# A change to a kernel

A Trainium2 kernel in raw Bass. Each change is traced through the code before it is run; then its result is given, and at the end why.

## The inputs

The reference program's inputs, by name, type and shape:

~~~text
x: float32 [8, 64, 256, 256]
L0_conv_weight_real: float32 [64, 64, 32, 32]
L0_conv_weight_imag: float32 [64, 64, 32, 32]
L1_conv_weight: float32 [64, 16, 3, 3]
L1_conv_bias: float32 [64]
L2_conv_kernel: float32 [7, 7]
L3_conv_w_in: float32 [384, 64]
L3_conv_w_dw: float32 [384, 1, 3, 3]
L3_conv_fft_filter: float32 [384, 1, 1, 8, 5]
L3_conv_w_out: float32 [64, 192]
~~~

## The kernel

This version passes the check below. Parts that the changes do not touch are left out, as marked.

~~~python
import numpy as np
import concourse.bass as bass
from concourse import mybir
from contextlib import ExitStack
FP32 = mybir.dt.float32
ALU = mybir.AluOpType
ACT = mybir.ActivationFunctionType
C, H, W = 64, 256, 256
P = 128
GROUPS = 32
MODES = 32
EPS = 1e-5
BANK = 512
CT = 8
# ... lines 15 to 23 left out
    def sbuf(self, name, shape):
        return self.stack.enter_context(self.nc.sbuf_tensor(f"{self.name}_{name}", shape, FP32))
    def psum(self, name, shape):
        return self.stack.enter_context(self.nc.psum_tensor(f"{self.name}_{name}", shape, FP32))
    def sem(self, name):
        return self.stack.enter_context(self.nc.semaphore(f"{self.name}_{name}"))
    def block(self):
        return self.stack.enter_context(self.nc.Block())
def finish_statistics(nc, name, moments, n, averager, stores, weights_dram=None):
    weighted = weights_dram is not None
    parts = weights_dram.shape[1] if weighted else 1
# ... lines 35 to 43 left out
        result = s.sbuf("result", [P, n, 2])
# ... lines 45 to 54 left out
        step = s.sem("step")
# ... lines 56 to 59 left out
        stored = s.sem("stored")
# ... lines 61 to 124 left out
        src = result[0:1, :, :].rearrange("p (b g) k -> p b g k", b=B)
        dst = stats_dram.rearrange("b (g t) k -> t b g k", t=2)
        return [(dst[t:t + 1, b, :, :], src[:, b, :, :]) for t in range(2) for b in range(B)]
    return stores
def spectral_forward(nc, x, consts, moments, modes_in, B):
    K2 = 2 * MODES
    NX = 4
    with Stage(nc, "fwd") as s:
# ... lines 133 to 136 left out
        stats = [s.sbuf(f"stats{i}", [P, CT // 2, 2, 6]) for i in range(2)]
        image_moments = s.sbuf("image_moments", [P, GROUPS, 2])
        rows_ps = [s.psum(f"rows_ps{i}", [P, 2, CT, K2]) for i in range(2)]
        QN = 4
        KQ = MODES // QN
        modes_ps = [s.psum(f"modes_ps{i}", [C, KQ, K2]) for i in range(QN)]
        consts_loaded = s.sem("consts_loaded")
# ... lines 144 to 149 left out
        may_aggregate = s.sem("may_aggregate")
        aggregated = s.sem("aggregated")
# ... lines 152 to 156 left out
            def load(b, t):
                for half in range(2):
                    src = x[b, t * CT:(t + 1) * CT, half * P:(half + 1) * P, :].rearrange("c h w -> h c w")
                    sp.dma_start(x_tile[t % NX][:, half, :, :], src).then_inc(x_loaded[t % NX], 16)
# ... lines 161 to 235 left out
def spectral_mix(nc, w_real, w_imag, stats_dram, modes_in, modes_out, B):
# ... lines 237 to 239 left out
    NB = MC // MB
    with Stage(nc, "mix") as s:
        norm = s.sbuf("norm", [P, B, 2])
        scale = s.sbuf("scale", [P, 2, B])
        shift = s.sbuf("shift", [P, B])
# ... lines 245 to 250 left out
        step = s.sem("step")
# ... lines 252 to 333 left out
def spectral_inverse(nc, x, y, consts, modes_out, moments, B):
    K2 = 2 * MODES
    with Stage(nc, "inv") as s:
# ... lines 337 to 340 left out
        rows = [s.sbuf(f"rows{i}", [P, CT, W]) for i in range(2)]
        stats = [s.sbuf(f"stats{i}", [P, CT // 2, 2, 6]) for i in range(2)]
        image_moments = s.sbuf("image_moments", [P, GROUPS, 2])
        HT = CT // 2
        rows_ps = [s.psum(f"rows_ps{i}", [K2, HT, W]) for i in range(2)]
        y_ps = [s.psum(f"y_ps{i}", [P, 2, W]) for i in range(4)]
        consts_loaded = s.sem("consts_loaded")
# ... lines 348 to 356 left out
        measured = s.sem("measured")
        may_aggregate = s.sem("may_aggregate")
        aggregated = s.sem("aggregated")
        cleared = s.sem("cleared")
# ... lines 361 to 365 left out
        def _(sp):
            sp.dma_start(g_cols[:, :], consts["g_cols"]).then_inc(consts_loaded, 16)
            sp.dma_start(g_rows[:, :, :], consts["g_rows"]).then_inc(consts_loaded, 16)
            def two_images(pair, first=False):
                for i in range(2):
                    sp.wait_ge(modes_used, pair * 2 + i + 1)
                    for top in range(2):
                        for part in range(2):
                            src = modes_out.rearrange("(r b) (x y) o -> r b y x o", r=2, y=MODES)
                            sp.dma_start(modes[i][top * MODES:(top + 1) * MODES, part, :, :],
                                         src[part ^ top, pair * 2 + i]).then_inc(modes_loaded[i], 16)
                    for t in range(NT):
                        n = (i * NT + t) % 4
                        if not first or i * NT + t >= 4:
                            sp.wait_ge(y_stored[n], pair * (32 * NT // 2) + 32 * ((i * NT + t) // 4))
# ... lines 381 to 388 left out
        def _(pool):
            with pool.Fori(0, B // 2) as pair:
                for m in range(2 * NT):
                    i, t = divmod(m, NT)
                    pool.wait_ge(measured, pair * (2 * NT) + m + 1)
                    nc.gpsimd.sem_inc(may_store, 1)
# ... lines 395 to 400 left out
        def _(pe):
            nc.tensor.sem_inc(modes_used, 2)
            pe.wait_ge(consts_loaded, 32)
            pe.wait_ge(cleared, 1)
            with pe.Fori(0, B // 2) as pair:
                for m in range(2 * NT):
                    i, t = divmod(m, NT)
                    if t == 0:
                        pe.wait_ge(modes_ready, pair * 2 + i + 1)
                    for part in range(2):
                        pe.wait_ge(rows_ready, pair * (4 * NT) + 2 * m + part + 1)
# ... lines 412 to 417 left out
                    if t == NT - 1:
                        pe.wait_ge(rows_done, pair * (4 * NT) + 2 * m + 2)
                        nc.tensor.sem_inc(modes_used, 1)
                    for part in range(2):
                        pe.wait_ge(rows_ready, pair * (4 * NT) + 2 * m + part + 3)
                        for j in range(HT // 2):
                            for half in range(2):
                                u = part * HT + j * 2 + half
                                pe.wait_ge(y_added, pair * (16 * NT) + 8 * m + u + 1)
                                c0 = part * HT + 2 * j
# ... lines 428 to 431 left out
        def _(act):
            nc.scalar.sem_inc(rows_ready, 2)
            with act.Fori(0, B // 2) as pair:
                for m in range(2 * NT):
                    i, t = divmod(m, NT)
                    if t == 0:
                        act.wait_ge(modes_loaded[i], pair * 64 + 64)
                        nc.scalar.activation(modes[i][MODES:K2, 1, :, :], modes[i][MODES:K2, 1, :, :],
                                             ACT.Copy, scale=-1.0).then_inc(modes_ready, 1)
                    for part in range(2):
                        act.wait_ge(rows_done, pair * (4 * NT) + 2 * m + part + 1)
# ... lines 443 to 445 left out
        def _(dve):
# ... lines 447 to 449 left out
            last.then_inc(cleared, 1)
            nc.vector.sem_inc(y_added, 4)
            mo = moments[:, :, :].rearrange("p (b i g) k -> p b i g k", b=B // 2, i=2)
            with dve.Fori(0, B // 2) as pair:
                for m in range(2 * NT):
                    i, t = divmod(m, NT)
                    n = m % 4
                    dve.wait_ge(x_loaded[n], pair * (32 * NT // 2) + 32 * (m // 4) + 32)
                    for j in range(CT // 2):
                        for half in range(2):
                            u = 2 * j + half
                            here = x_tile[n][:, half, 2 * j:2 * j + 2, :]
                            dve.wait_ge(y_done, pair * (16 * NT) + 8 * m + u + 1)
                            nc.vector.tensor_tensor(here, y_ps[u % 4][:, :, :], here, ALU.add).then_inc(y_added, 1)
                            if u >= 1:
                                pj, ph = divmod(u - 1, 2)
                                dve.wait_ge(y_added, pair * (16 * NT) + 8 * m + u + 4)
                                nc.vector.bn_stats(stats[m % 2][:, pj, ph, :],
                                                   x_tile[n][:, ph, 2 * pj:2 * pj + 2, :])
                    dve.wait_ge(y_added, pair * (16 * NT) + 8 * m + 8 + 4)
                    nc.vector.bn_stats(stats[m % 2][:, CT // 2 - 1, 1, :],
                                       x_tile[n][:, 1, CT - 2:CT, :]).then_inc(measured, 1)
                    dve.wait_ge(measured, pair * (2 * NT) + m + 1)
                    nc.vector.sem_inc(may_aggregate, 1)
                    for j in range(CT // 2):
                        last = nc.vector.bn_aggr(image_moments[:, t * CT // 2 + j, :], stats[m % 2][:, j, :, :])
                    if t == NT - 1:
                        last.then_inc(aggregated, 1)
                        dve.wait_ge(aggregated, pair * 2 + i + 1)
                        nc.vector.tensor_copy(mo[:, pair, i, :, :], image_moments[:, :, :])
def constants():
    k = np.arange(MODES)
    h = np.arange(H)
    ang = 2 * np.pi * np.outer(h, k) / H
    root = np.sqrt(float(H))
    cos, sin = np.cos(ang) / root, np.sin(ang) / root
    double = np.where(k == 0, 1.0, 2.0)
    f_rows = np.concatenate([cos, -sin], 1).reshape(2, P, 2 * MODES).transpose(1, 0, 2)
    f_cols = np.stack([np.concatenate([cos, -sin], 1), np.concatenate([sin, cos], 1)], 1)
    f_cols = f_cols.reshape(2, P, 2, 2 * MODES).transpose(1, 0, 2, 3)
    g_cols = np.concatenate([(cos * double).T, -(sin * double).T], 0)
    g_rows = np.concatenate([cos.T, -sin.T], 0).reshape(2 * MODES, 2, P)
    zeros = P - 2 * MODES
    g_cols = np.pad(g_cols, ((0, zeros), (0, 0)))
    g_rows = np.pad(g_rows, ((0, zeros), (0, 0), (0, 0)))
    out = {"f_rows": f_rows, "f_cols": f_cols, "g_cols": g_cols, "g_rows": g_rows,
           "average_all": np.full((P, P), 1.0 / P)}
    return {n: np.ascontiguousarray(v, dtype=np.float32) for n, v in out.items()}
# ... lines 498 to 651 stand in the diff
                nc.gpsimd.memset(normed[i][:, :, :], 0.0).then_inc(cleared, 1)
        @block.scalar
# ... lines 654 to 744 stand in the diff
KR = KS // 2
def half_layout_stores(stats_dram, B):
    def stores(result):
        pairs = []
        for q in range(2):
            src = result[64 * q:64 * q + 1, :, :].rearrange("p (b t d) k -> p b t d k", b=B, d=2)
            dst = stats_dram.rearrange("b (t q d e) k -> q e b t d k", q=2, d=2, e=2)
            pairs += [(dst[q:q + 1, e, b, :, :, :], src[:, b, :, :, :]) for e in range(2) for b in range(B)]
        return pairs
    return stores
def depthwise_mish(nc, x, y, consts, kernel_all, kernel_halo, stats_dram, moments, B):
    NS = 4
    NV = H // 64
    HB = 64
    TAPS_LOADED = 16 * 2 * KS * 2
    TILES = 4
    CAP = float(np.exp(20.0))
    with Stage(nc, "dw") as s:
        x_tile = [s.sbuf(f"x{i}", [P, NV, 4, W]) for i in range(NS)]
        norm = [s.sbuf(f"norm{i}", [P, 4, 2]) for i in range(NS)]
        padded = [s.sbuf(f"padded{i}", [P, NV, 4, W + 2 * KR]) for i in range(2)]
        edge = [s.sbuf(f"edge{i}", [P, NV, 4, W]) for i in range(2)]
        band = s.sbuf("band", [P, KS, HB])
        band_edge = s.sbuf("band_edge", [P, HB])
# ... lines 769 to 773 left out
        stats = s.sbuf("stats", [P, 2, NV, 6])
        image_moments = s.sbuf("image_moments", [P, 2 * NT, 2])
        ps = [s.psum(f"ps{v}", [P, 2, 2, W]) for v in range(NV)]
        consts_loaded = s.sem("consts_loaded")
        cleared = s.sem("cleared")
        bands_ready = s.sem("bands_ready")
        step = s.sem("step")
# ... lines 781 to 785 left out
        may_multiply = s.sem("may_multiply")
        may_gate = s.sem("may_gate")
        may_aggregate = s.sem("may_aggregate")
# ... lines 789 to 796 left out
        measured = s.sem("measured")
        aggregated = s.sem("aggregated")
# ... lines 799 to 810 left out
        def _(sp):
            for dst, src in ((k_all[:, :], kernel_all), (place[:, :, :], consts["place"]),
                             (place_halo[:, :, :], consts["place_halo"]), (k_halo[:, :], kernel_halo)):
                sp.dma_start(dst, src).then_inc(consts_loaded, 16)
            def load(b, t, first=False):
                n = t % NS
                if not first:
                    sp.wait_ge(y_stored[n], b * (YL * NT // NS) + YL * (t // NS))
                for q in range(2):
                    hp = slice(HB * q, HB * q + HB)
                    for v in range(NV):
                        sp.dma_start(x_tile[n][hp, v, :, :], set_of(x, b, t, q, v)).then_inc(x_loaded[n], 16)
                    c0 = t * CT + 4 * q
                    sp.dma_start(norm[n][hp, :, :], stats_dram[b, c0:c0 + 4, :].partition_broadcast(HB)
                                 ).then_inc(x_loaded[n], 16)
            AHEAD = NS - 1
            for t in range(AHEAD):
                load(0, t, True)
            def image(b, first, last):
                for t in range(NT):
                    sp.wait_ge(summed, (b * NT + t + 1) * NV + NV)
                    for q in range(2):
                        for v in range(NV):
                            sp.dma_start(set_of(y, b, t, q, v), x_tile[t % NS][HB * q:HB * q + HB, v, :, :]
                                         ).then_inc(y_stored[t % NS], 16)
                    nt = t + AHEAD
                    if nt < NT:
                        load(b, nt, first and nt < NS)
                    elif not last:
                        load(b + 1, nt - NT)
# ... lines 841 to 844 left out
        def _(pool):
            for i in range(2):
                nc.gpsimd.memset(padded[i][:, :, :, :], 0.0)
                nc.gpsimd.memset(edge[i][:, :, :, :], 0.0).then_inc(cleared, 1)
            pool.wait_ge(cleared, 2)
            with pool.Fori(0, B) as b:
                for t in range(NT):
                    i = t % 2
                    pool.wait_ge(normalised, b * NT + t + 1)
                    nc.gpsimd.sem_inc(may_copy, 1)
                    for q in range(2):
                        for kw in range(KS):
                            p0 = HB * q + KR * kw
# ... lines 858 to 865 left out
        def _(act):
            act.wait_ge(cleared, 2)
            def normalise(b, t):
                i, n = t % 2, t % NS
                act.wait_ge(x_loaded[n], b * (XL * NT // NS) + XL * (t // NS) + XL)
                act.wait_ge(conv_done, (b * NT + t + 1) * (NV * TILES))
                nc.scalar.sem_inc(may_normalise, 1)
                nc.scalar.activation(padded[i][:, :, 0:2, KR:KR + W], x_tile[n][:, :, 0:2, :],
                                     ACT.Identity, scale=norm[n][:, 0, 0:1], bias=norm[n][:, 0, 1:2])
                for q in range(2):
                    own, other = slice(HB * q, HB * q + HB), slice(HB - HB * q, P - HB * q)
# ... lines 877 to 880 left out
            def image(b, first, last):
                for t in range(NT):
                    if t < NT - 1:
                        normalise(b, t + 1)
                    elif not last:
                        normalise(b + 1, 0)
                    for h in range(2):
                        for v in range(2 * h, 2 * h + 2):
                            at = (b * NT + t) * NV + v
                            act.wait_ge(conv_done, (at + 1) * TILES + 2 * NV * TILES)
                            act.wait_ge(summed, at + 1)
                            nc.scalar.sem_inc(may_gate, 1)
                            nc.scalar.activation(gate[h][:, v % 2, :, :], ps[v][:, :, :, :].rearrange("p d c w -> p (d c) w"),
                                                 ACT.Exp).then_inc(exp_ready, 1)
                        half = (b * NT + t) * 2 + h
                        act.wait_ge(cap_ready, 2 * half + 2)
                        nc.scalar.activation(gate[h][:, :, :, :], gate[h][:, :, :, :], ACT.Ln, bias=1.0).then_inc(log_ready, 1)
                        act.wait_ge(log_ready, half + 1)
                        nc.scalar.activation(gate[h][:, :, :, :], gate[h][:, :, :, :], ACT.Tanh).then_inc(tanh_ready, 1)
            images(act, image)
        @block.tensor
        def _(pe):
            nc.tensor.sem_inc(conv_done, 2 * NV * TILES)
            pe.wait_ge(bands_ready, 1)
            with pe.Fori(0, B) as b:
                for t in range(NT):
# ... lines 907 to 909 left out
                    for v in range(NV):
                        pe.wait_ge(product_ready, (b * NT + t) * NV + v + 1)
                        nc.tensor.sem_inc(may_multiply, 1)
                        for kw in range(KS + 1):
                            for q in range(2):
                                for d in range(2):
                                    rows = slice(HB * q, HB * q + HB)
                                    out = HB * (q if d == 0 else 1 - q)
                                    dst = ps[v][out:out + HB, d, :, :]
# ... lines 919 to 980 left out
    src, dst = (np.arange(P) % 64)[:, None], np.arange(64)[None, :]
# ... lines 982 to 984 left out
        for kw in range(KS):
# ... lines 986 to 996 left out
    for first in (0, 32, 64, 96):
        k_halo[first:first + KR * KS] = np.repeat(turned.T, KR, axis=0)
    return np.ascontiguousarray(k_all), k_halo
PATCH = 8
CIN = 384
def patch_filter_block(nc, x, y, consts, w_in, w_dw, filt, w_out, stats_dram, B):
    S = H // PATCH
    NB = 4
    HW_ = W // 2
    PX = PATCH * PATCH
    NJ = 4
    CTS = CIN // P
    PTS = CTS - 1
    TAPS = 9
    CHAIN = TAPS - 1
    HR = PATCH // 2
    NX = 2
    with Stage(nc, "l3") as s:
        x_in = [s.sbuf(f"x_in{i}", [P, PATCH, HW_]) for i in range(NX)]
        x_res = s.sbuf("x_res", [P, PATCH // 2, W])
        normed = s.sbuf("normed", [P, 2 * NJ * 2, PATCH, PATCH])
# ... lines 1018 to 1024 left out
        norm = s.sbuf("norm", [P, B, 2])
# ... lines 1026 to 1040 left out
        consts_loaded = s.sem("consts_loaded")
# ... lines 1042 to 1046 left out
        normed_ready = s.sem("normed_ready")
# ... lines 1048 to 1077 left out
            def image(b, first, last):
                def ahead(q, i, lead):
                    if isinstance(q, int) and q + lead >= S:
                        return None if last else (b + 1, q + lead - S, (i + lead) % NB)
                    return b, q + lead, (i + lead) % NB
                def strip(q, i):
                    before = None if first and isinstance(q, int) and q == 0 else (b, q - 1, (i - 1) % NB)
                    step(before, (b, q, i), ahead(q, i, 2), ahead(q, i, 3))
                if first:
                    for i in range(NB):
                        strip(i, i)
                with eng.Fori(1 if first else 0, S // NB - 1) as j:
                    for i in range(NB):
                        strip(j * NB + i, i)
                for i in range(NB):
                    strip(S - NB + i, i)
                if last:
                    step((b, S - 1, NB - 1), None, None, None)
# ... lines 1096 to 1133 left out
            def store(b, q):
                for e in range(2):
                    sp.dma_start(rows_of(y, b, q, e), x_res[e * C:(e + 1) * C, :, :]).then_inc(y_stored, 16)
# ... lines 1137 to 1159 left out
            def image(b, last):
                tail = 2 * NB
                with sp.Fori(0, (S - tail) // NB) as j:
                    for i in range(NB):
                        step(b, j * NB + i, i, last)
                for q in range(S - tail, S):
                    step(b, q, q % NB, last)
# ... lines 1167 to 1327 left out
        def _(act):
# ... lines 1329 to 1400 left out
            def base(strip, h):
# ... lines 1402 to 1407 left out
                nc.scalar.activation(acc[h][:, :, :], grid[i][:, PTS, h * HR + kh:h * HR + kh + HR, kw:kw + W], ACT.Identity,
                                     scale=w_dw_s[:, PTS, TAPS - 1:TAPS], bias=zero[:, 0, :]).then_inc(base_ready, 1)
# ... lines 1410 to 1421 left out
            def step(ended, conv, made, begun):
# ... lines 1423 to 1455 left out
        def _(dve):
            dve.wait_ge(consts_loaded, 16 * NCONSTS)
# ... lines 1458 to 1465 left out
            def scale(strip, k):
# ... lines 1467 to 1472 left out
            def gate(strip, ct):
                q, i = number(strip), strip[2]
                for a in range(2):
                    here = gated[i % 2][ct][:, a, :, :]
# ... lines 1477 to 1479 left out
            def tap(strip, h, t):
                a, i = number(strip), strip[2]
                kh, kw = divmod(t, 3)
                if t == 0:
                    dve.wait_ge(base_ready, 2 * a + h + 1)
                else:
                    dve.wait_ge(chain, (2 * a + h) * CHAIN + t)
                nc.vector.scalar_tensor_tensor(acc[h][:, :, :], grid[i][:, PTS, h * HR + kh:h * HR + kh + HR, kw:kw + W],
                                               w_dw_s[:, PTS, t:t + 1], acc[h][:, :, :], ALU.mult, ALU.add
                                               ).then_inc(chain, 1)
# ... lines 1490 to 1495 left out
            def add_x(strip):
# ... lines 1497 to 1499 left out
                nc.vector.sem_inc(may_start, 1)
                nc.vector.tensor_tensor(x_res[:, :, :], ps_conv[:, :, 0, :], x_res[:, :, :], ALU.add
                                        ).then_inc(y_ready, 1)
            def step(ended, conv, made, begun):
# ... lines 1504 to 1530 left out
def patch_constants():
# ... lines 1532 to 1534 left out
    for kx, ky in [(kx, ky) for ky in range(n // 2 + 1) for kx in range(n)]:
        own = ky in (0, n // 2)
# ... lines 1537 to 1554 left out
def projection_layouts(w_in, w_dw, filt, w_out):
# ... lines 1556 to 1559 left out
    first = np.tile(w_out.T[0:P].reshape(4, 32, C).transpose(1, 0, 2), (4, 1, 1))
    w_out = np.concatenate([first, np.tile(w_out.T[P:CIN // 2], (2, 1))[:, None, :]], 1)
    return w_in, w_dw, filt, np.ascontiguousarray(w_out)
def build(nc, B, x, w_real, w_imag, dil_taps, dil_bias, kernel_all, kernel_halo, w_in, w_dw, filt, w_out, consts, y):
# ... lines 1564 to 1567 left out
    stats = [scratch(f"norm{i}", [B, C, 2]) for i in range(4)]
    modes_mixed = scratch("modes_mixed", [2 * B, MODES * MODES, C])
    with Stage(nc, "layer0a") as s:
        moments = s.sbuf("moments", [P, B * GROUPS, 2])
        modes_in = s.sbuf("modes_in", [P, MODES, MODES, 2 * B])
        spectral_forward(nc, x, consts, moments, modes_in, B)
        finish_statistics(nc, "norm0", moments, B * GROUPS, consts["average_all"], row_layout_stores(stats[0], B))
        spectral_mix(nc, w_real, w_imag, stats[0], modes_in, modes_mixed, B)
    with Stage(nc, "layer0b") as s:
        moments = s.sbuf("moments", [P, B * GROUPS, 2])
        spectral_inverse(nc, x, x1, consts, modes_mixed, moments, B)
        finish_statistics(nc, "norm1", moments, B * GROUPS, consts["average_all"], row_layout_stores(stats[1], B))
    with Stage(nc, "layer1") as s:
        moments = s.sbuf("moments", [P, NPARTS, B * len(DILATIONS), 2])
        dilated_conv(nc, x1, x2, dil_taps, dil_bias, stats[1], consts["slot_masks"], moments, B)
        finish_statistics(nc, "norm2", moments, B * len(DILATIONS), consts["sum_pairs"],
                          channel_layout_stores(stats[2], B), consts["part_weights"])
    with Stage(nc, "layer2") as s:
        moments = s.sbuf("moments", [P, B * 2 * NT, 2])
        depthwise_mish(nc, x2, x3, consts, kernel_all, kernel_halo, stats[2], moments, B)
        finish_statistics(nc, "norm3", moments, B * 2 * NT, consts["average_halves"], half_layout_stores(stats[3], B))
    patch_filter_block(nc, x3, y, consts, w_in, w_dw, filt, w_out, stats[3], B)
def kernel(x, L0_conv_weight_real, L0_conv_weight_imag, L1_conv_weight, L1_conv_bias, L2_conv_kernel,
           L3_conv_w_in, L3_conv_w_dw, L3_conv_fft_filter, L3_conv_w_out):
    import concourse.bacc as bacc
    from concourse.bass_utils import run_bass_kernel_spmd
    B = x.shape[0]
    consts = {**constants(), **dilated_constants(), **mish_constants(), **patch_constants()}
# ... lines 1596 to 1605 stand in the diff
    arrays = {f"in_{k}": np.ascontiguousarray(v) for k, v in arrays.items()}
    tables = {f"const_{k}": v for k, v in consts.items()}
    nc = bacc.Bacc("TRN2", target_bir_lowering=False, num_devices=1)
    def declare(name, a):
        return nc.dram_tensor(name, a.shape, mybir.dt.from_np(a.dtype), kind="ExternalInput").ap()
    ins = {k[3:]: declare(k, v) for k, v in arrays.items()}
    const_aps = {k[6:]: declare(k, v) for k, v in tables.items()}
    y = nc.dram_tensor("out_y", [B, C, H, W], FP32, kind="ExternalOutput").ap()
    build(nc, B, consts=const_aps, y=y, **ins)
    r = run_bass_kernel_spmd(nc, [{**arrays, **tables}], core_ids=[0])
    return r.results[0]["out_y"]
~~~

## The check

Each version is built for the chip and then run in the instruction-level simulator with its race detector on. The run must end, and the outputs must be finite and agree with the reference within bounds. A version can fail by a data race, a semaphore race, a deadlock, NaN or inf, wrong values, a read of memory that it has not written, or a refusal by the build. The simulator fills memory that was never written with NaN and refuses most reads of bytes that still belong to an earlier tile.

## Change 1, to the kernel above

~~~diff
--- before.py
+++ after.py
@@ -498,154 +498,157 @@
 DILATIONS = (1, 6, 12, 18)
 GROUP = C // len(DILATIONS)
 SLOTS = P // GROUP
-RUN = SLOTS - 2
 MARGIN = max(DILATIONS)
-def dilated_rows(d):
-    columns = []
-    for k in range(-(-H // (RUN * d))):
-        for f in range(d):
-            row = k * RUN * d + f - d
-            inside = [s for s in range(SLOTS) if 0 <= row + s * d < H]
-            if inside[-1] > 0:
-                columns.append((inside[0], inside[-1]))
-    return columns
-def dilated_parts(d):
-    parts = []
-    for i, (_, last) in enumerate(dilated_rows(d)):
-        last = min(last, RUN)
-        if parts and parts[-1][2] == last:
-            parts[-1][1] = i + 1
-        else:
-            parts.append([i, i + 1, last])
-    return parts
 NPARTS = 3
+def dilated_layouts(weight, bias):
+    NG = len(DILATIONS)
+    slot, channel = slot_channel()
+    w = weight.reshape(NG, GROUP, GROUP, 3, 3)
+    taps = np.zeros((P, NG, 3, P), weight.dtype)
+    for kh in range(3):
+        at = (slot[:, None] - slot[None, :] + 1 - kh) % SLOTS == 0
+        p_in, p_out = np.nonzero(at)
+        taps[p_in, :, :, p_out] = w[:, channel[p_out], channel[p_in], kh, :].transpose(1, 0, 2)
+    return taps, bias.reshape(NG, GROUP).T[channel]
+def slot_channel():
+    p = np.arange(P)
+    return p // 32 * 2 + p % 2, p % 32 // 2
+def dilated_blocks(d):
+    whole = H // (SLOTS * d)
+    runs = [(0, whole * d, SLOTS - 1)]
+    left = H - whole * SLOTS * d
+    if left:
+        last, more = divmod(left, d)
+        if more:
+            runs.append((whole * d, whole * d + more, last))
+        runs.append((whole * d + more, (whole + 1) * d, last - 1))
+    return runs
 def channel_layout_stores(stats_dram, B):
     def stores(result):
-        src = result[0:GROUP, :, :].rearrange("c (b q) k -> c b q k", b=B)
+        src = result[0:2 * GROUP:2, :, :].rearrange("c (b q) k -> c b q k", b=B)
         dst = stats_dram.rearrange("b (q c) k -> c b q k", c=GROUP)
         return [(dst[:, b, :, :], src[:, b, :, :]) for b in range(B)]
     return stores
 def dilated_conv(nc, x, y, taps_dram, bias_dram, stats_dram, slot_masks, moments, B):
     NG = len(DILATIONS)
-    NX = 3
+    NX = 2
     PAIR = BANK // W
-    LARGEST = 24
-    rows = [dilated_rows(d) for d in DILATIONS]
-    chunks = []
-    for g, d in enumerate(DILATIONS):
-        n = len(rows[g])
-        size = LARGEST // d * d if d > 1 else PAIR * (-(-n // (2 * PAIR)))
-        chunks += [(g, c, min(c + size, n)) for c in range(0, n, size)]
-    NC = len(chunks)
-    assert NC % NX == 0
-    items = [[(g, c, min(c + PAIR, c1)) for c in range(c0, c1, PAIR)] for g, c0, c1 in chunks]
-    ends = [sum(len(i) for i in items[:n + 1]) for n in range(NC)]
-    NI = ends[-1]
-    def pieces(c, output):
-        g, c0, c1 = chunks[c]
+    NPS = 7
+    runs = [dilated_blocks(d) for d in DILATIONS]
+    columns = [r[-1][1] for r in runs]
+    LARGEST = max(columns)
+    items = [n // PAIR for n in columns]
+    NI = sum(items)
+    first_item = [sum(items[:g]) for g in range(NG)]
+    split = [24, 18]
+    assert all(split[g % NX] % d == 0 for g, d in enumerate(DILATIONS))
+    parts = [[(0, split[g % NX] // d), (split[g % NX] // d, columns[g] // d)] for g, d in enumerate(DILATIONS)]
+    NK = max(len(r) for r in runs)
+    def transfers(dram, tile, b, g, part):
         d = DILATIONS[g]
-        found = []
-        for s in (range(1, RUN + 1) if output else range(SLOTS)):
-            for k in range(c0 // d, -(-c1 // d)):
-                n = sum(a <= s <= z for a, z in rows[g][k * d:(k + 1) * d])
-                if n:
-                    first = k * RUN * d + (s - 1) * d
-                    before = found[-1] if found else None
-                    if (before and before[0] == s and before[3] == n == d
-                            and (d == 1 or before[4] + (before[2] + 1) * RUN * d <= H)):
-                        before[2] += 1
-                    else:
-                        found.append([s, k * d - c0, 1, n, first])
-        return found
-    loads = [pieces(c, False) for c in range(NC)]
-    stores = [pieces(c, True) for c in range(NC)]
-    def finished(dmas, b, c):
-        own = [16 * len(dmas[m]) for m in range(c % NX, NC, NX)]
-        return b * sum(own) + sum(own[:c // NX + 1])
-    kinds = [sorted(set(rows[g])) for g in range(NG)]
-    assert all((0, SLOTS - 1) in kinds[g] for g in range(NG))
-    NK = max(len(k) for k in kinds)
+        k0, k1 = parts[g][part]
+        whole = min(k1, H // (SLOTS * d))
+        for slot in range(SLOTS):
+            p0 = 32 * (slot // 2) + slot % 2
+            mine = tile[p0:p0 + 31:2, :, :]
+            v = dram[b, g * GROUP:(g + 1) * GROUP, :, :]
+            if whole > k0 and d == 1:
+                yield v[:, k0 * SLOTS + slot:(whole - 1) * SLOTS + slot + 1:SLOTS, :], mine[:, k0:whole, :]
+            elif whole > k0:
+                rows = v[:, k0 * SLOTS * d:whole * SLOTS * d, :].rearrange("c (k s r) w -> s c k (r w)", s=SLOTS, r=d)
+                yield rows[slot], mine[:, k0 * d:whole * d, :].rearrange("c (k r) w -> c k (r w)", r=d)
+            if k1 > whole:
+                first = whole * SLOTS * d + slot * d
+                n = min(d, H - first)
+                if n > 0:
+                    yield v[:, first:first + n, :], mine[:, whole * d:whole * d + n, :]
+    def count(g, part):
+        d = DILATIONS[g]
+        k0, k1 = parts[g][part]
+        whole = min(k1, H // (SLOTS * d))
+        tail = sum(H > (whole * SLOTS + slot) * d for slot in range(SLOTS)) if k1 > whole else 0
+        return (SLOTS if whole > k0 else 0) + tail
+    def landed(b, g, part):
+        own = [16 * count(m, part) for m in range(g % NX, NG, NX)]
+        return b * sum(own) + sum(own[:g // NX + 1])
     with Stage(nc, "dil") as s:
         raw = [s.sbuf(f"raw{i}", [P, LARGEST, W]) for i in range(NX)]
         normed = [s.sbuf(f"normed{i}", [P, LARGEST, W + 2 * MARGIN]) for i in range(NX)]
         taps = s.sbuf("taps", [P, NG, 3, P])
         bias = s.sbuf("bias", [P, NG])
-        masks = s.sbuf("masks", [P, SLOTS, SLOTS])
+        masks = s.sbuf("masks", [P, SLOTS])
         norm = s.sbuf("norm", [P, B, NG, 2])
         norm_of = s.sbuf("norm_of", [P, NG, NK, B, 2])
-        stats = s.sbuf("stats", [P, max(ends), 6])
+        stats = s.sbuf("stats", [P, NI, 6])
         image_moments = s.sbuf("image_moments", [P, NPARTS, NG, 2])
-        ps = [s.psum(f"ps{i}", [P, PAIR, W]) for i in range(8)]
+        ps = [s.psum(f"ps{i}", [P, PAIR, W]) for i in range(NPS)]
         cleared = s.sem("cleared")
         consts_loaded = s.sem("consts_loaded")
         kinds_ready = s.sem("kinds_ready")
-        loaded = [s.sem(f"loaded{i}") for i in range(NX)]
-        stored = [s.sem(f"stored{i}") for i in range(NX)]
+        loaded = [[s.sem(f"loaded{i}{part}") for part in range(2)] for i in range(NX)]
+        stored = [[s.sem(f"stored{i}{part}") for part in range(2)] for i in range(NX)]
         may_normalise = s.sem("may_normalise")
         normed_ready = s.sem("normed_ready")
+        may_multiply = s.sem("may_multiply")
+        upper_done = s.sem("upper_done")
         item_done = s.sem("item_done")
         item_added = s.sem("item_added")
-        out_ready = s.sem("out_ready")
+        measured = s.sem("measured")
         may_aggregate = s.sem("may_aggregate")
         aggregated = s.sem("aggregated")
         block = s.block()
-        def transfers(dram, b, c, dmas):
-            g = chunks[c][0]
-            step = RUN * DILATIONS[g]
-            for slot, at, blocks, n, first in dmas[c]:
-                v = dram[b, g * GROUP:(g + 1) * GROUP, :, :]
-                tile = raw[c % NX][slot * GROUP:(slot + 1) * GROUP, at:at + blocks * n, :]
-                if n == 1:
-                    yield v[:, first:first + (blocks - 1) * step + 1:step, :], tile
-                elif blocks == 1:
-                    yield v[:, first:first + n, :], tile
-                else:
-                    v = v[:, first:first + blocks * step, :].rearrange("c (k r) w -> c k r w", r=step)
-                    yield v[:, :, 0:n, :], tile.rearrange("c (k r) w -> c k r w", r=n)
+        LAG = 2
+        def group_of(m):
+            return max(g for g in range(NG) if first_item[g] <= m)
+        UPPER, DONE = [0], [0]
+        for m in range(NI):
+            g = group_of(m)
+            d, c0 = DILATIONS[g], (m - first_item[g]) * PAIR
+            UPPER.append(UPPER[-1] + 4 - (c0 >= columns[g] - d))
+            DONE.append(DONE[-1] + 4 - (c0 + PAIR <= d))
+        NORMS = sum(len(r) for r in runs)
+        def norms_before(g, n):
+            return sum(len(r) for r in runs[:g]) + n
+        def last_item(g, part):
+            return first_item[g] + -(-parts[g][part][1] * DILATIONS[g] // PAIR)
         @block.sync
         def _(sp):
-            sp.wait_ge(cleared, 2 * NX + 1)
-            for s_out in range(1, RUN + 1):
-                for kh in range(3):
-                    s_in = s_out + kh - 1
-                    sp.dma_start(taps[s_in * GROUP:(s_in + 1) * GROUP, :, :, s_out * GROUP:(s_out + 1) * GROUP],
-                                 taps_dram[:, :, 3 * kh:3 * kh + 3, :]).then_inc(consts_loaded, 16)
+            sp.wait_ge(cleared, 2 * NX)
+            sp.dma_start(taps[:, :, :, :], taps_dram).then_inc(consts_loaded, 16)
+            sp.dma_start(bias[:, :], bias_dram).then_inc(consts_loaded, 16)
+            sp.dma_start(masks[:, :], slot_masks).then_inc(consts_loaded, 16)
             for slot in range(SLOTS):
-                mine = slice(slot * GROUP, (slot + 1) * GROUP)
-                sp.dma_start(bias[mine, :], bias_dram).then_inc(consts_loaded, 16)
-                sp.dma_start(norm[mine, :, :, :], stats_dram.rearrange("b (g c) k -> c b g k", c=GROUP)
+                p0 = 32 * (slot // 2) + slot % 2
+                sp.dma_start(norm[p0:p0 + 31:2, :, :, :], stats_dram.rearrange("b (g c) k -> c b g k", c=GROUP)
                              ).then_inc(consts_loaded, 16)
-            sp.dma_start(masks[:, :, :], slot_masks).then_inc(consts_loaded, 16)
-            def load(b, c):
-                for src, dst in transfers(x, b, c, loads):
-                    sp.dma_start(dst, src).then_inc(loaded[c % NX], 16)
-            def store(b, c):
-                for dst, src in transfers(y, b, c, stores):
-                    sp.dma_start(dst, src).then_inc(stored[c % NX], 16)
-            AHEAD = NX - 1
-            for c in range(AHEAD):
-                load(0, c)
-            def image(b, first, last):
-                for c in range(NC):
-                    sp.wait_ge(out_ready, b * NC + c + 1)
-                    store(b, c)
-                    if c + AHEAD < NC or not last:
-                        if c > 0:
-                            sp.wait_ge(stored[(c - 1) % NX], finished(stores, b, c - 1))
-                        elif not first:
-                            sp.wait_ge(stored[NX - 1], finished(stores, b - 1, NC - 1))
-                        if c + AHEAD < NC:
-                            load(b, c + AHEAD)
-                        else:
-                            load(b + 1, c + AHEAD - NC)
-            image(0, True, B == 1)
-            if B > 2:
-                with sp.Fori(1, B - 1) as b:
-                    image(b, False, False)
+            def load(b, g, part):
+                for src, dst in transfers(x, raw[g % NX], b, g, part):
+                    sp.dma_start(dst, src).then_inc(loaded[g % NX][part], 16)
+            def store(b, g, part):
+                for dst, src in transfers(y, raw[g % NX], b, g, part):
+                    sp.dma_start(dst, src).then_inc(stored[g % NX][part], 16)
+            for g in range(NX):
+                for part in range(2):
+                    load(0, g, part)
+            def image(b, last):
+                for g in range(NG):
+                    for part in range(2):
+                        sp.wait_ge(measured, b * NI + last_item(g, part))
+                        store(b, g, part)
+                        ahead = g + NX
+                        if ahead < NG or not last:
+                            sp.wait_ge(stored[g % NX][part], landed(b, g, part))
+                            if ahead < NG:
+                                load(b, ahead, part)
+                            else:
+                                load(b + 1, ahead - NG, part)
             if B > 1:
-                image(B - 1, False, True)
-            for n in range(NX):
-                sp.wait_ge(stored[n], finished(stores, B - 1, NC - NX + n))
+                with sp.Fori(0, B - 1) as b:
+                    image(b, False)
+            image(B - 1, True)
+            for g in range(NG - NX, NG):
+                for part in range(2):
+                    sp.wait_ge(stored[g % NX][part], landed(B - 1, g, part))
         @block.gpsimd
         def _(pool):
             for i in range(NX):
@@ -654,91 +657,100 @@
         def _(act):
             act.wait_ge(kinds_ready, 1)
             with act.Fori(0, B) as b:
-                for c, (g, c0, c1) in enumerate(chunks):
-                    i = c % NX
-                    act.wait_ge(loaded[i], finished(loads, b, c))
-                    act.wait_ge(item_done, b * NI + (ends[c - NX] + NI if c >= NX else ends[c - NX]))
+                for g in range(NG):
+                    i = g % NX
+                    for part in range(2):
+                        act.wait_ge(loaded[i][part], landed(b, g, part))
+                    before = (g - NX) % NG
+                    end = first_item[before] + items[before] + (NI if g >= NX else 0)
+                    act.wait_ge(item_done, b * DONE[NI] + (DONE[end] if g < NX else DONE[NI] + DONE[end - NI]))
                     nc.scalar.sem_inc(may_normalise, 1)
-                    j = c0
-                    while j < c1:
-                        end = j
-                        while end < c1 and rows[g][end] == rows[g][j]:
-                            end += 1
-                        scale = norm_of[:, g, kinds[g].index(rows[g][j]), b, :]
-                        last = nc.scalar.activation(normed[i][:, j - c0:end - c0, MARGIN:MARGIN + W],
-                                                    raw[i][:, j - c0:end - c0, :], ACT.Identity,
-                                                    scale=scale[:, 0:1], bias=scale[:, 1:2])
-                        j = end
-                    last.then_inc(normed_ready, 1)
+                    for n, (j0, j1, last) in enumerate(runs[g]):
+                        scale = norm_of[:, g, n, b, :]
+                        nc.scalar.activation(normed[i][:, j0:j1, MARGIN:MARGIN + W], raw[i][:, j0:j1, :], ACT.Identity,
+                                             scale=scale[:, 0:1], bias=scale[:, 1:2]).then_inc(normed_ready, 1)
         @block.tensor
         def _(pe):
-            nc.tensor.sem_inc(item_done, NI)
-            pe.wait_ge(consts_loaded, 16 * (RUN * 3 + SLOTS * 2 + 1))
+            nc.tensor.sem_inc(item_done, DONE[NI])
+            pe.wait_ge(consts_loaded, 16 * (3 + SLOTS))
+            def tap(m, h, j, kw):
+                g = group_of(m)
+                d, n = DILATIONS[g], columns[g]
+                c0 = (m - first_item[g]) * PAIR
+                shift = d if (h, j) == (0, 3) else -d if (h, j) == (1, 0) else 0
+                col = MARGIN + (kw - 1) * d
+                a0, a1 = max(c0, -shift), min(c0 + PAIR, n - shift)
+                if a0 >= a1:
+                    return
+                alone = d > 1 and (j == 0 and c0 < d or j == 3 and c0 >= n - d)
+                edge = max(a0, min(a1, n - d)) if h == 1 and j == 3 and not alone else a1
+                for f0, f1 in ((a0, edge), (edge, a1)):
+                    if f0 < f1:
+                        last = nc.tensor.matmul(
+                            ps[m % NPS][32 * j:32 * j + 32, f0 - c0:f1 - c0, :],
+                            taps[64 * h:64 * h + 64, g, kw, 32 * j:32 * j + 32],
+                            normed[g % NX][64 * h:64 * h + 64, f0 + shift:f1 + shift, col:col + W],
+                            start=(kw == 0 and (h == 0 or alone)), stop=(kw == 2 and f1 == a1 and (h == 1 or alone)))
+                if kw == 2:
+                    last.then_inc(item_done if h else upper_done, 1)
             with pe.Fori(0, B) as b:
-                m = 0
-                for c, (g, c0, _) in enumerate(chunks):
-                    d = DILATIONS[g]
-                    pe.wait_ge(normed_ready, b * NC + c + 1)
-                    for _, j0, j1 in items[c]:
-                        if m == 0:
-                            pe.wait_ge(item_added, b * NI + 1)
-                        elif m >= 8:
-                            pe.wait_ge(item_added, b * NI + (m - 8 + 1) + 1)
-                        for kw in range(3):
-                            col = MARGIN + (kw - 1) * d
-                            last = nc.tensor.matmul(ps[m % 8][:, 0:j1 - j0, :], taps[:, g, kw, :],
-                                                    normed[c % NX][:, j0 - c0:j1 - c0, col:col + W],
-                                                    start=(kw == 0), stop=(kw == 2))
-                        last.then_inc(item_done, 1)
-                        m += 1
+                for step in range(NI + LAG):
+                    m, late = step, step - LAG
+                    if m < NI:
+                        g = group_of(m)
+                        if m == first_item[g]:
+                            pe.wait_ge(normed_ready, b * NORMS + norms_before(g, len(runs[g])))
+                        pe.wait_ge(item_added, b * NI + m + 1)
+                    if late >= 0:
+                        pe.wait_ge(upper_done, b * UPPER[NI] + UPPER[late + 1])
+                    nc.tensor.sem_inc(may_multiply, 1)
+                    for kw in range(3):
+                        for j in range(4):
+                            if m < NI:
+                                tap(m, 0, j, kw)
+                            if late >= 0:
+                                tap(late, 1, j, kw)
         @block.vector
         def _(dve):
             for i in range(NX):
                 nc.vector.memset(raw[i][:, :, :], 0.0).then_inc(cleared, 1)
             nc.vector.memset(image_moments[:, :, :, :], 0.0)
-            nc.vector.memset(taps[:, :, :, :], 0.0).then_inc(cleared, 1)
-            nc.vector.sem_inc(item_added, 1)
-            dve.wait_ge(consts_loaded, 16 * (RUN * 3 + SLOTS * 2 + 1))
+            nc.vector.sem_inc(item_added, NPS)
+            dve.wait_ge(consts_loaded, 16 * (3 + SLOTS))
             for g in range(NG):
-                for k, (lo, hi) in enumerate(kinds[g]):
-                    last = nc.vector.tensor_scalar(norm_of[:, g, k, :, :], norm[:, :, g, :],
-                                                   masks[:, lo, hi:hi + 1], None, ALU.mult)
+                for n, (_, _, final) in enumerate(runs[g]):
+                    last = nc.vector.tensor_scalar(norm_of[:, g, n, :, :], norm[:, :, g, :],
+                                                   masks[:, final:final + 1], None, ALU.mult)
             last.then_inc(kinds_ready, 1)
             mo = moments[:, :, :, :].rearrange("p m (b q) k -> p m b q k", b=B)
             with dve.Fori(0, B) as b:
-                m = 0
-                for c, (g, c0, c1) in enumerate(chunks):
-                    for _, j0, j1 in items[c]:
-                        dve.wait_ge(item_done, b * NI + m + 1 + NI)
-                        here = raw[c % NX][:, j0 - c0:j1 - c0, :]
-                        nc.vector.scalar_tensor_tensor(here, ps[m % 8][:, 0:j1 - j0, :], bias[:, g:g + 1], here,
+                for g in range(NG):
+                    for item in range(items[g]):
+                        m = first_item[g] + item
+                        dve.wait_ge(item_done, b * DONE[NI] + DONE[NI] + DONE[m + 1])
+                        here = raw[g % NX][:, item * PAIR:item * PAIR + PAIR, :]
+                        nc.vector.scalar_tensor_tensor(here, ps[m % NPS][:, :, :], bias[:, g:g + 1], here,
                                                        ALU.add, ALU.add).then_inc(item_added, 1)
-                        dve.wait_ge(item_added, b * NI + m + 1 + 1)
-                        last = nc.vector.bn_stats(stats[:, m, :], here)
-                        m += 1
-                    last.then_inc(out_ready, 1)
-                    if c1 == len(rows[g]):
-                        dve.wait_ge(out_ready, b * NC + c + 1)
-                        nc.vector.sem_inc(may_aggregate, 1)
-                        m0 = m - -(-c1 // PAIR)
-                        for part, (j0, j1, _) in enumerate(dilated_parts(DILATIONS[g])):
-                            last = nc.vector.bn_aggr(image_moments[:, part, g, :],
-                                                     stats[:, m0 + j0 // PAIR:m0 + -(-j1 // PAIR), :])
-                        if g == NG - 1:
-                            last.then_inc(aggregated, 1)
+                        dve.wait_ge(item_added, b * NI + m + 1 + NPS)
+                        nc.vector.bn_stats(stats[:, m, :], here).then_inc(measured, 1)
+                    dve.wait_ge(measured, b * NI + first_item[g] + items[g])
+                    nc.vector.sem_inc(may_aggregate, 1)
+                    for part, (j0, j1, _) in enumerate(runs[g]):
+                        last = nc.vector.bn_aggr(image_moments[:, part, g, :],
+                                                 stats[:, first_item[g] + j0 // PAIR:first_item[g] + j1 // PAIR, :])
+                last.then_inc(aggregated, 1)
                 dve.wait_ge(aggregated, b + 1)
                 for part in range(NPARTS):
                     nc.vector.tensor_copy(mo[:, part, b, :, :], image_moments[:, part, :, :])
 def dilated_constants():
-    slot = np.arange(P) // GROUP
-    pair = np.arange(P) % GROUP // 2
-    first, last = np.meshgrid(np.arange(SLOTS), np.arange(SLOTS), indexing="ij")
-    masks = (slot[:, None, None] >= first) & (slot[:, None, None] <= last)
+    slot, channel = slot_channel()
+    masks = slot[:, None] <= np.arange(SLOTS)
     weights = np.zeros((P, NPARTS, len(DILATIONS)))
     for g, d in enumerate(DILATIONS):
-        for part, (j0, j1, last) in enumerate(dilated_parts(d)):
-            weights[:, part, g] = ((slot >= 1) & (slot <= last)) * (j1 - j0) / (2.0 * H)
+        for part, (j0, j1, last) in enumerate(dilated_blocks(d)):
+            weights[:, part, g] = (slot <= last) * (j1 - j0) / (2.0 * H)
     assert np.allclose(weights.sum((0, 1)), C // len(DILATIONS) // 2)
+    pair = channel // 2
     out = {"sum_pairs": pair[:, None] == pair[None, :], "slot_masks": masks, "part_weights": weights}
     return {n: np.ascontiguousarray(v, dtype=np.float32) for n, v in out.items()}
 KS = 7
@@ -1596,10 +1608,10 @@
     kernel_all, kernel_halo = mish_kernels(np.asarray(L2_conv_kernel))
     w_in, w_dw, filt, w_out = projection_layouts(*map(np.asarray, (L3_conv_w_in, L3_conv_w_dw, L3_conv_fft_filter,
                                                                   L3_conv_w_out)))
+    dil_taps, dil_bias = dilated_layouts(np.asarray(L1_conv_weight), np.asarray(L1_conv_bias))
     arrays = {
         "x": np.asarray(x), "w_real": np.asarray(L0_conv_weight_real), "w_imag": np.asarray(L0_conv_weight_imag),
-        "dil_taps": np.asarray(L1_conv_weight).reshape(4, 16, 16, 9).transpose(2, 0, 3, 1),
-        "dil_bias": np.asarray(L1_conv_bias).reshape(4, 16).T,
+        "dil_taps": dil_taps, "dil_bias": dil_bias,
         "kernel_all": kernel_all, "kernel_halo": kernel_halo,
         "w_in": w_in, "w_dw": w_dw, "filt": filt, "w_out": w_out,
     }
~~~

### Trace

1. The hunks in order.
 - `dilated_rows`/`dilated_parts` go. `dilated_layouts`, `slot_channel` and `dilated_blocks` arrive, and `channel_layout_stores` reads `result[0:2 * GROUP:2]`.
 - In `dilated_conv`, `raw`/`normed` go from three to two buffers of 36 columns, PSUM goes to 7 banks, and `transfers`, `count` and `landed` replace the chunk pieces.
 - `loaded`/`stored` become 2x2. `may_multiply`, `upper_done` and `measured` are new, and `out_ready` goes.
 - SP gets new constants, loads and stores by halves. ACT normalises per group. PE uses 64x32 tiles with `LAG = 2`. DVE, the masks and weights, and the host arrays follow.

2. Layout. `dilated_blocks`:
 - d=1: (0,32,7).
 - d=6: whole 5, left 16, giving (0,30,7), (30,34,2), (34,36,1).
 - d=12: (0,24,7), (24,28,5), (28,36,4).
 - d=18: (0,18,7), (18,22,6), (22,36,5).

 Columns are 32, 36, 36, 36; items are 16, 18, 18, 18; `NI` = 70; `first_item` is 0, 16, 34, 52. All run edges are even, so no item of two columns straddles a run and the `j0 // PAIR` slices of `bn_aggr` are exact. `NI` is a multiple of 7, so bank m % 7 continues across images.

3. Space. `raw` is 73,728 bytes and `normed` is 2·36·292·4 = 84,096. With `taps` 6,144 and `stats` 1,680 the sum is about 166 KB, well under the roughly 208 KiB usable. Seven PSUM tensors of 2 KiB take seven banks.

4. Taps. `at` selects slot_in = slot_out + kh - 1 modulo 8. The indexed target has shape (N, 4, 3); the right side is (4, N, 3), transposed to (N, 4, 3). Does the wrap meet the right column? Slot 7 feeding slot 0 belongs to the block before, and (h,j) = (1,0) uses shift -d. Slot 0 feeding slot 7 belongs to the next block, and (0,3) uses +d. Quadrants 1 and 2 need slots 1..6 unshifted. Every neighbour is covered once.

5. Transfers. Slot p0 is `32 * (slot // 2) + slot % 2`, and 16 partitions step by 2 from it; the highest slice is 97:128:2. The step is in dim 0, where the Trainium skill's DMA page puts the partition walk; the one-row step rule is for compute engines. Parts in columns: g0 0..24..32, g1 0..18..36, g2 0..24..36, g3 0..18..36. Groups sharing a buffer share the split, so a load of part 0 for g+2 cannot touch part 1 still in use.

6. Does `count` agree with the yields? g1 part 1 has k0=3, k1=6, whole=5: 8 yields, plus a tail from row 240 for slots 0, 1, 2 (6, 6, 4 rows), so 11. `count` gives 8 + 3. g3 part 1 has whole=1, not above k0=1: tail only, slots 0..6, so 7 both ways. `landed` closes for loads and stores alike.

7. Constants. SP waits `cleared` 4: two DVE memsets of `raw` and two Pool memsets of `normed`. `taps` is now wholly written by DMA, so its memset is not missed. DMAs number 3 + 8 and the waits are `16 * (3 + SLOTS)`. Shapes match: taps (128,4,3,128), bias (128,4), masks (128,8).

8. Slots past row 255 are never loaded. Do they carry garbage into the convolution? `raw` begins at 0 and later holds finite results; the mask makes both scale and bias zero there, so `normed` is 0. Their statistics get weight zero. The weights sum to 256·16/512 = 8 per group, meeting the assert. `result` partitions 0, 2, ..., 30 are slot 0's channels 0..15.

9. PE counts. (0,3) is empty for c0 >= n-d: 0+3+6+9 = 18 items, so `UPPER[NI]` = 262. (1,0) is empty for c0+2 <= d: again 18, so `DONE[NI]` = 262. Both formulas match the early return in `tap`, which skips the increment. At d=1, c0=0, (1,0) still does column 1; at c0=30, (0,3) still does column 30. Neither is subtracted.

10. Accumulation flags. For j=0 with c0 < d and d > 1, h=0 is alone and starts and stops. For j=3 with c0 >= n-d, h=1 is alone and starts. At d=1, c0=30, j=3: h=0 starts on column 30 only, and h=1 is split into 30 and 31, both without start. Is column 31 stale? The Trainium skill's PSUM page says a start clears the bits of the whole bank in the written quadrants. Column 31's bit is therefore clear: kw=0 overwrites and kw=1,2 add. Column 30 adds. The result is right. Column 0 at c0=0 gets its final write with stop false, but stop has no hardware effect and h=1 still closes that quadrant's group in column 1.

11. Two row tiles in one bank would collide. At step 10, h=0 writes item 10 (bank 3) while h=1 writes item 8 (bank 1). Before h=1 of item 8, `upper_done` must reach `UPPER[9]`, hence all h=0 matmuls of item 8 are complete. Column tiles of one row tile may share a bank. Operands start at partitions 0/64 and outputs at 0/32/64/96, legal positions.

12. Bank reuse. `item_added` starts at 7. m=0 needs 1; m=7 needs 8, which is item 0 added; m=69 needs 70, item 62; image 1's m=0 needs 71, item 63, which held bank 0. DVE's add waits `DONE[NI] + DONE[m+1]`; PE matmuls complete in program order, so the counts mean whole items. The bank tenure closes on both sides.

13. `normed` reuse. g=0, b=0 needs `DONE[52]`, covered by the initial 262. At b=1 it needs 262 + `DONE[52]`, group 2 of image 0 finished. g=2 needs 262 + `DONE[16]`. Could this hang? Item 15's lower half runs at step 17, in group 1, well before group 2's first step 34. At the image end, steps 70 and 71 drain the lag before the next image. No cycle appears. `normed_ready` totals 1+3+3+3 = 10 per image, matching `NORMS`.

14. `raw` reuse. Stores wait `measured` at 12 and 16 for g0, 25 and 34 for g1, 46 and 52 for g2, 61 and 70 for g3: exactly the items in each part. The bn_stats behind `measured` waits on its own add, `b * NI + m + 1 + NPS`. The next load waits the part's `stored`; ACT then waits both `loaded` halves. Unloaded slots written by DVE are ordered to ACT by the same `measured`, `stored`, `loaded` chain.

15. DVE tail. `aggregated` is raised after group 3's last `bn_aggr` and waited before the copies; `measured` precedes each group's aggregation. A next-image bn_stats into `stats` follows that wait. Each ordering semaphore has matching counts, and `may_multiply` has no waiter.

16. Weighing. The riskiest access is h=1 adding into banks begun by h=0 from another row tile; `pe.wait_ge(upper_done, b * UPPER[NI] + UPPER[late + 1])` closes it, and the split at column 31 keeps the written bits uniform. What stays unproved is the builder's view of step-2 partition slices and of a column whose last write has no stop. The forecast is a pass.

Verdict before the run: it passes the check (chance of passing: 78 in 100).

### Result

The version passed the check.

## Why change 1 passed

A near version failed with a data race:

~~~text
PsumBankConflict: PSUM bank conflict (core 0): PE WRITE(dil_ps1) and the earlier PE WRITE(dil_ps1) both use PSUM bank 1, partitions 0-31, and nothing orders them: the earlier instruction is PE instruction #5142 and engine PE is only synchronized with PE instructions through #5124. PSUM collision: two Tensor Engine matmuls from different row tiles (stationary operands at SBUF partitions 64 and 0, tiling mode 64x32) write the same PSUM bank quadrant (partitions 0-31 and 0-31) without ordering. The PE array runs different row tiles of one tiling mode concurrently; on trn2 this is NRT error 1004 (PSUM_COLLISION) at 4 or more fp32 columns per matmul and silently wrong sums at 1-2 columns.
[cut]
~~~

From that version to this one (the hunks that bear on the fault; 3 others are left out):

~~~diff
--- before.py
+++ after.py
@@ -592,5 +591,6 @@
         normed_ready = s.sem("normed_ready")
         may_multiply = s.sem("may_multiply")
-        pair_done = s.sem("pair_done")
+        upper_done = s.sem("upper_done")
+        item_done = s.sem("item_done")
         item_added = s.sem("item_added")
         measured = s.sem("measured")
@@ -598,6 +598,13 @@
         aggregated = s.sem("aggregated")
         block = s.block()
-        TILES = 8
-        NP = NI // 2
+        LAG = 2
+        def group_of(m):
+            return max(g for g in range(NG) if first_item[g] <= m)
+        UPPER, DONE = [0], [0]
+        for m in range(NI):
+            g = group_of(m)
+            d, c0 = DILATIONS[g], (m - first_item[g]) * PAIR
+            UPPER.append(UPPER[-1] + 4 - (c0 >= columns[g] - d))
+            DONE.append(DONE[-1] + 4 - (c0 + PAIR <= d))
         NORMS = sum(len(r) for r in runs)
         def norms_before(g, n):
@@ -665,34 +672,43 @@
         @block.tensor
         def _(pe):
-            nc.tensor.sem_inc(pair_done, NP * TILES)
+            nc.tensor.sem_inc(item_done, DONE[NI])
             pe.wait_ge(consts_loaded, 16 * (3 + SLOTS))
+            def tap(m, h, j, kw):
+                g = group_of(m)
+                d, n = DILATIONS[g], columns[g]
+                c0 = (m - first_item[g]) * PAIR
+                shift = d if (h, j) == (0, 3) else -d if (h, j) == (1, 0) else 0
+                col = MARGIN + (kw - 1) * d
+                a0, a1 = max(c0, -shift), min(c0 + PAIR, n - shift)
+                if a0 >= a1:
+                    return
+                alone = d > 1 and (j == 0 and c0 < d or j == 3 and c0 >= n - d)
+                edge = max(a0, min(a1, n - d)) if h == 1 and j == 3 and not alone else a1
+                for f0, f1 in ((a0, edge), (edge, a1)):
+                    if f0 < f1:
+                        last = nc.tensor.matmul(
+                            ps[m % NPS][32 * j:32 * j + 32, f0 - c0:f1 - c0, :],
+                            taps[64 * h:64 * h + 64, g, kw, 32 * j:32 * j + 32],
+                            normed[g % NX][64 * h:64 * h + 64, f0 + shift:f1 + shift, col:col + W],
+                            start=(kw == 0 and (h == 0 or alone)), stop=(kw == 2 and f1 == a1 and (h == 1 or alone)))
+                if kw == 2:
+                    last.then_inc(item_done if h else upper_done, 1)
             with pe.Fori(0, B) as b:
-                for g, d in enumerate(DILATIONS):
-                    i, n = g % NX, columns[g]
-                    pe.wait_ge(normed_ready, b * NORMS + norms_before(g, len(runs[g])))
-                    for pair in range(items[g] // 2):
-                        m = first_item[g] + 2 * pair
-                        pe.wait_ge(item_added, b * NI + m + 2)
-                        nc.tensor.sem_inc(may_multiply, 1)
-                        for turn in range(2):
-                            for kw in range(3):
-                                col = MARGIN + (kw - 1) * d
-                                for j in range(4):
-                                    for h in range(2):
-                                        e = h ^ turn
-                                        c0 = (2 * pair + e) * PAIR
-                                        c1 = c0 + PAIR
-                                        shift = d if (h, j) == (0, 3) else -d if (h, j) == (1, 0) else 0
-                                        a0, a1 = max(c0 + shift, 0), min(c1 + shift, n)
-                                        alone = d > 1 and (j == 0 and c0 < d or j == 3 and c1 > n - d)
-                                        if a0 >= a1:
-                                            continue
-                                        out = ps[(m + e) % NPS][32 * j:32 * j + 32, a0 - shift - c0:a1 - shift - c0, :]
-                                        last = nc.tensor.matmul(
-                                            out, taps[64 * h:64 * h + 64, g, kw, 32 * j:32 * j + 32],
-                                            normed[i][64 * h:64 * h + 64, a0:a1, col:col + W],
-                                            start=(kw == 0 and (turn == 0 or alone)), stop=(kw == 2 and (turn == 1 or alone)))
-                                        if kw == 2 and (turn == 1 or alone):
-                                            last.then_inc(pair_done, 1)
+                for step in range(NI + LAG):
+                    m, late = step, step - LAG
+                    if m < NI:
+                        g = group_of(m)
+                        if m == first_item[g]:
+                            pe.wait_ge(normed_ready, b * NORMS + norms_before(g, len(runs[g])))
+                        pe.wait_ge(item_added, b * NI + m + 1)
+                    if late >= 0:
+                        pe.wait_ge(upper_done, b * UPPER[NI] + UPPER[late + 1])
+                    nc.tensor.sem_inc(may_multiply, 1)
+                    for kw in range(3):
+                        for j in range(4):
+                            if m < NI:
+                                tap(m, 0, j, kw)
+                            if late >= 0:
+                                tap(late, 1, j, kw)
         @block.vector
         def _(dve):
~~~

The change splits each contraction into two 64-row halves, so items generally take matmuls from row tile 0 and row tile 64 into the same bank and quadrant. The PSUM skill page states the deciding rule: different row tiles may not write one PSUM bank at once, and software must order them. The TensorE page's in-order completion does not remove that need.

The near version alternated `e = h ^ turn`. Turn 0 gave one half to each item of a pair, and turn 1 gave the other half to the same banks. Its only printed PE wait inside the pair loop, on `item_added`, stood before both turns, so nothing ordered turn 1 after turn 0. The message names this: `dil_ps1`, partitions 0-31, stationary operands at 64 and 0, earlier instruction #5142, PE synchronized only through #5124. Which item and turn it caught is not printed; a turn-1 write after its turn-0 write is likely.

The passing version runs h=1 two items late, behind `pe.wait_ge(upper_done, b * UPPER[NI] + UPPER[late + 1])`. Within a step, items m and m-2 use different banks of the seven. `item_added` orders a bank's next tenant. d=1's last column needs no second start: h=0's start cleared the bank's bits in that quadrant, so h=1's first tap overwrites there. The `(edge, a1)` split only keeps the bits uniform within each matmul. No chip run is shown.

The trace in hindsight. Step 11 decided it: it named the two row tiles in one bank and the `upper_done` wait that orders them. Step 10 covered the written bits at column 31, and step 9 the increments skipped for empty taps; recounting gives 280 - 18 = 262 for both `UPPER[NI]` and `DONE[NI]`. Step 12 recounts too: image 1's item 0 needs 71 = 7 + 64, so item 63, bank 0.



The result settles step 16's doubts for the build and simulator: step-2 partition slices in DMAs, and a column whose last write carries no stop. How step 8's zero weights are applied stands in left-out lines of `finish_statistics`.

When a matmul's contraction is split over row tiles of one tiling mode that accumulate into one PSUM bank, look for a completion wait or an explicit drain on the tensor engine between the two tiles' writes to each bank and quadrant, and count a wait's increments where edge taps are skipped.
